# Reordering the tensor-engine stream of a fused depool and gated-linear-attention kernel: state, attention and key-value products interleaved with projections

A Trainium2 kernel in raw Bass, reviewed for correctness before it was run.

## The reference

~~~python
import numpy as np
import jax
import jax.numpy as jnp
def _softmax(x, axis=-1):
    return jax.nn.softmax(x, axis=axis)
def _gelu(x):
    return jax.nn.gelu(x, approximate=True)
def _silu(x):
    return jax.nn.silu(x)
def _sigmoid(x):
    return jax.nn.sigmoid(x)
def _layernorm(x, axis=-1, eps=1e-05):
    m = jnp.mean(x, axis=axis, keepdims=True)
    v = jnp.var(x, axis=axis, keepdims=True)
    return (x - m) / jnp.sqrt(v + eps)
def _scatter_add(tgt, idx, src, axis=0):
    return tgt.at[idx].add(src)
def _segment_sum(src, seg, n):
    return jax.ops.segment_sum(src, seg, n)
kernel_name = 'mk_xattn_ffn_d1_seqx_r2_7a6f9c'
def setup_inputs(seed: int=0):
    np.random.seed(seed)
    _w = jnp.asarray
    def _rec_inputs():
        import jax
        import jax.numpy as jnp
        _rk = jax.random.key(seed)
        x = -0.0003929 + 0.9999 * jax.random.normal(jax.random.fold_in(_rk, 1), (8, 1024, 512), jnp.float32)
        _lenS = 1024 - jax.random.randint(jax.random.fold_in(_rk, 7), (8,), 0, max(1, 1024 // 4) + 1, jnp.int32)
        _lenS2 = 1601 - jax.random.randint(jax.random.fold_in(_rk, 8), (8,), 0, max(1, 1601 // 4) + 1, jnp.int32)
        _ctx_2048P = jax.random.normal(jax.random.fold_in(_rk, 11), (8, 16, 1024), jnp.float32)
        _ctx_2048c = jax.random.dirichlet(jax.random.fold_in(_rk, 511), 0.3 * jnp.ones((16,), jnp.float32), (8, 1601))
        _ctx_2048t = jnp.einsum('bsk,bkd->bsd', _ctx_2048c, _ctx_2048P)
        _ctx_2048t = _ctx_2048t * jax.lax.rsqrt(jnp.mean(jnp.square(_ctx_2048t)) + 1e-12) * 0.953939
        ctx_2048 = 4.13588e-05 + 0.999923 * (_ctx_2048t + 0.3 * jax.random.normal(jax.random.fold_in(_rk, 611), (8, 1601, 1024), jnp.float32))
        _validS = jnp.arange(1024)[None, :] < _lenS[:, None]
        _validS2 = jnp.arange(1601)[None, :] < _lenS2[:, None]
        _causal = jnp.tril(jnp.ones((1024, 1024), dtype=bool))
        mask_BxS2_if0 = jnp.where(jnp.ones((8, 1601), dtype=bool), 4, 0).astype(jnp.int32)
        return (x, ctx_2048, mask_BxS2_if0)
    x, ctx_2048, mask_BxS2_if0 = _rec_inputs()
    def _L0_xattn_setup():
        import jax, jax.numpy as jnp
        import numpy as np
        B, L, P = (4, 2048, 512)
        D_MODEL = 512
        D_GLOBAL = 1024
        HEADDIM = 32
        EPSILON = 0.001
        RMS_EPS = 1e-05
        def rmsnorm(x, g, eps=RMS_EPS):
            var = jnp.mean(jnp.square(x), axis=-1, keepdims=True)
            return x * jax.lax.rsqrt(var + eps) * g
        def _hnet_depool(h, h_patch_full, patch_lens):
            h_patch = h_patch_full[..., :D_MODEL]
            bsz, plen = (h_patch.shape[0], h_patch.shape[1])
            seqlen = h.shape[1]
            logp = jnp.full((bsz, plen), -EPSILON, dtype=jnp.float32)
            bidx = jnp.cumsum(patch_lens, axis=1) - 1
            boundary_mask = jnp.zeros((bsz, seqlen), dtype=jnp.int32)
            boundary_mask = boundary_mask.at[jnp.arange(bsz)[:, None], bidx].set(1)
            dt = (-jnp.log(-jnp.expm1(logp))).astype(h_patch.dtype)
            x = h_patch / dt[..., None]
            n_heads = D_MODEL // HEADDIM
            A = -jnp.ones((n_heads,), dtype=jnp.float32)
            bcoef = jnp.exp(logp).astype(h_patch.dtype)
            x4 = x.reshape(bsz, plen, n_heads, HEADDIM)
            a = jnp.exp(dt[:, :, None] * A[None, None, :])
            u = (dt * bcoef)[:, :, None, None] * x4
            a_b = jnp.broadcast_to(a[..., None], u.shape)
            def comb(lft, rgt):
                aL, uL = lft
                aR, uR = rgt
                return (aL * aR, uL * aR + uR)
            _, s = jax.lax.associative_scan(comb, (a_b, u), axis=1)
            depool = s.reshape(bsz, plen, D_MODEL)
            plug = jnp.clip(jnp.cumsum(boundary_mask, axis=1) - 1, 0, plen - 1)
            depool_out = depool[jnp.arange(bsz)[:, None], plug]
            return depool_out + h
        key = jax.random.key(seed)
        k1, k2, k3, k4 = jax.random.split(key, 4)
        embeds = jax.random.normal(k1, (B, L, D_MODEL), dtype=jnp.float32)
        patch_embeds = jax.random.normal(k2, (B, P, D_GLOBAL), dtype=jnp.float32)
        patch_lens = jnp.full((B, P), L // P, dtype=jnp.int64)
        W_in = jax.random.normal(k3, (D_MODEL, D_MODEL), dtype=jnp.float32) * 0.02
        b_in = jnp.zeros((D_MODEL,), dtype=jnp.float32)
        g_res = jnp.ones((D_MODEL,), dtype=jnp.float32)
        g_init = jnp.ones((D_GLOBAL,), dtype=jnp.float32)
        return {'embeds': embeds, 'patch_embeds': patch_embeds, 'patch_lens': patch_lens, 'W_in': W_in, 'b_in': b_in, 'g_res': g_res, 'g_init': g_init}
    _L0_xattn_all = _L0_xattn_setup()
    _L0_xattn_in = {k: v for k, v in _L0_xattn_all.items() if k in ('W_in', 'b_in', 'g_res', 'g_init')}
    del _L0_xattn_all
    def _L0_ffn_setup():
        import jax, jax.numpy as jnp
        import numpy as np
        from jax import lax
        H, DK, DV, N_EXP, CHUNK = (8, 64, 64, 4, 64)
        LORA, GATE_LR = (64, 16)
        NORMALIZER = 16.0
        EPS = 1e-05
        def chunk_gla(q, k, v, gk, C=CHUNK):
            L, h, dk = q.shape
            dv = v.shape[-1]
            nc = L // C
            qc, kc, vc, gc = (t.reshape(nc, C, h, -1) for t in (q, k, v, gk))
            g = jnp.cumsum(gc, axis=1)
            g_last = g[:, -1]
            qg = qc * jnp.exp(g)
            kg = kc * jnp.exp(-g)
            A = jnp.einsum('cthd,cshd->chts', qg, kg)
            A = A * jnp.tril(jnp.ones((C, C), q.dtype))
            o_intra = jnp.einsum('chts,cshe->cthe', A, vc)
            k_out = kc * jnp.exp(g_last[:, None] - g)
            chunk_kv = jnp.einsum('cthd,cthe->chde', k_out, vc)
            decay = jnp.exp(g_last)
            def step(S, inp):
                kv, dec, qg_c = inp
                o_inter = jnp.einsum('thd,hde->the', qg_c, S)
                return (S * dec[..., None] + kv, o_inter)
            S0 = jnp.zeros((h, dk, dv), q.dtype)
            _, o_inter = lax.scan(step, S0, (chunk_kv, decay, qg))
            return (o_intra + o_inter).reshape(L, h, dv)
        key = jax.random.key(seed)
        ks = jax.random.split(key, 20)
        B, L, Dh = (1, 2048, 512)
        KD, VD = (H * DK, H * DV)
        w = lambda i, shape: jax.random.normal(ks[i], shape, jnp.float32) * 0.02
        return {'x': jax.random.normal(ks[0], (B, L, Dh), jnp.float32), 'Wq': w(1, (Dh, KD)), 'Wk': w(2, (Dh, KD)), 'Wv': w(3, (Dh, VD)), 'Wqa': w(4, (Dh, LORA)), 'Wqb': w(5, (LORA, KD)), 'Wka': w(6, (Dh, LORA)), 'Wkb': w(7, (LORA, KD)), 'Wg1a': w(8, (Dh, GATE_LR)), 'Wg1b': w(9, (GATE_LR, KD)), 'bg1': jnp.zeros((KD,), jnp.float32), 'Wg2a': w(10, (Dh, GATE_LR)), 'Wg2b': w(11, (GATE_LR, KD)), 'bg2': jnp.zeros((KD,), jnp.float32), 'We': w(12, (Dh, N_EXP)), 'Wga': w(13, (Dh, LORA)), 'Wgb': w(14, (LORA, VD)), 'norm_w': jnp.ones((DV,), jnp.float32), 'Wo': w(15, (VD, Dh))}
    _L0_ffn_all = _L0_ffn_setup()
    _L0_ffn_in = {k: v for k, v in _L0_ffn_all.items() if k in ('Wq', 'Wk', 'Wv', 'Wqa', 'Wqb', 'Wka', 'Wkb', 'Wg1a', 'Wg1b', 'bg1', 'Wg2a', 'Wg2b', 'bg2', 'We', 'Wga', 'Wgb', 'norm_w', 'Wo')}
    del _L0_ffn_all
    return {'x': x, 'ctx_2048': ctx_2048, 'mask_BxS2_if0': mask_BxS2_if0, 'L0_xattn_W_in': _L0_xattn_in['W_in'], 'L0_xattn_b_in': _L0_xattn_in['b_in'], 'L0_xattn_g_res': _L0_xattn_in['g_res'], 'L0_xattn_g_init': _L0_xattn_in['g_init'], 'L0_ffn_Wq': _L0_ffn_in['Wq'], 'L0_ffn_Wk': _L0_ffn_in['Wk'], 'L0_ffn_Wv': _L0_ffn_in['Wv'], 'L0_ffn_Wqa': _L0_ffn_in['Wqa'], 'L0_ffn_Wqb': _L0_ffn_in['Wqb'], 'L0_ffn_Wka': _L0_ffn_in['Wka'], 'L0_ffn_Wkb': _L0_ffn_in['Wkb'], 'L0_ffn_Wg1a': _L0_ffn_in['Wg1a'], 'L0_ffn_Wg1b': _L0_ffn_in['Wg1b'], 'L0_ffn_bg1': _L0_ffn_in['bg1'], 'L0_ffn_Wg2a': _L0_ffn_in['Wg2a'], 'L0_ffn_Wg2b': _L0_ffn_in['Wg2b'], 'L0_ffn_bg2': _L0_ffn_in['bg2'], 'L0_ffn_We': _L0_ffn_in['We'], 'L0_ffn_Wga': _L0_ffn_in['Wga'], 'L0_ffn_Wgb': _L0_ffn_in['Wgb'], 'L0_ffn_norm_w': _L0_ffn_in['norm_w'], 'L0_ffn_Wo': _L0_ffn_in['Wo']}
def reference(x, ctx_2048, mask_BxS2_if0, L0_xattn_W_in, L0_xattn_b_in, L0_xattn_g_res, L0_xattn_g_init, L0_ffn_Wq, L0_ffn_Wk, L0_ffn_Wv, L0_ffn_Wqa, L0_ffn_Wqb, L0_ffn_Wka, L0_ffn_Wkb, L0_ffn_Wg1a, L0_ffn_Wg1b, L0_ffn_bg1, L0_ffn_Wg2a, L0_ffn_Wg2b, L0_ffn_bg2, L0_ffn_We, L0_ffn_Wga, L0_ffn_Wgb, L0_ffn_norm_w, L0_ffn_Wo):
    import jax
    import jax.numpy as jnp
    def _L0_xattn_ref(embeds, patch_embeds, patch_lens, W_in, b_in, g_res, g_init):
        import jax, jax.numpy as jnp
        import numpy as np
        B, L, P = (4, 2048, 512)
        D_MODEL = 512
        D_GLOBAL = 1024
        HEADDIM = 32
        EPSILON = 0.001
        RMS_EPS = 1e-05
        def rmsnorm(x, g, eps=RMS_EPS):
            var = jnp.mean(jnp.square(x), axis=-1, keepdims=True)
            return x * jax.lax.rsqrt(var + eps) * g
        def _hnet_depool(h, h_patch_full, patch_lens):
            h_patch = h_patch_full[..., :D_MODEL]
            bsz, plen = (h_patch.shape[0], h_patch.shape[1])
            seqlen = h.shape[1]
            logp = jnp.full((bsz, plen), -EPSILON, dtype=jnp.float32)
            bidx = jnp.cumsum(patch_lens, axis=1) - 1
            boundary_mask = jnp.zeros((bsz, seqlen), dtype=jnp.int32)
            boundary_mask = boundary_mask.at[jnp.arange(bsz)[:, None], bidx].set(1)
            dt = (-jnp.log(-jnp.expm1(logp))).astype(h_patch.dtype)
            x = h_patch / dt[..., None]
            n_heads = D_MODEL // HEADDIM
            A = -jnp.ones((n_heads,), dtype=jnp.float32)
            bcoef = jnp.exp(logp).astype(h_patch.dtype)
            x4 = x.reshape(bsz, plen, n_heads, HEADDIM)
            a = jnp.exp(dt[:, :, None] * A[None, None, :])
            u = (dt * bcoef)[:, :, None, None] * x4
            a_b = jnp.broadcast_to(a[..., None], u.shape)
            def comb(lft, rgt):
                aL, uL = lft
                aR, uR = rgt
                return (aL * aR, uL * aR + uR)
            _, s = jax.lax.associative_scan(comb, (a_b, u), axis=1)
            depool = s.reshape(bsz, plen, D_MODEL)
            plug = jnp.clip(jnp.cumsum(boundary_mask, axis=1) - 1, 0, plen - 1)
            depool_out = depool[jnp.arange(bsz)[:, None], plug]
            return depool_out + h
        h = rmsnorm(embeds, g_res)
        h = jnp.einsum('bld,ed->ble', h, W_in) + b_in
        h_patch = rmsnorm(patch_embeds, g_init)
        return _hnet_depool(h, h_patch, patch_lens)
    def _L0_ffn_ref(x, Wq, Wk, Wv, Wqa, Wqb, Wka, Wkb, Wg1a, Wg1b, bg1, Wg2a, Wg2b, bg2, We, Wga, Wgb, norm_w, Wo):
        import jax, jax.numpy as jnp
        import numpy as np
        from jax import lax
        H, DK, DV, N_EXP, CHUNK = (8, 64, 64, 4, 64)
        LORA, GATE_LR = (64, 16)
        NORMALIZER = 16.0
        EPS = 1e-05
        def chunk_gla(q, k, v, gk, C=CHUNK):
            L, h, dk = q.shape
            dv = v.shape[-1]
            nc = L // C
            qc, kc, vc, gc = (t.reshape(nc, C, h, -1) for t in (q, k, v, gk))
            g = jnp.cumsum(gc, axis=1)
            g_last = g[:, -1]
            qg = qc * jnp.exp(g)
            kg = kc * jnp.exp(-g)
            A = jnp.einsum('cthd,cshd->chts', qg, kg)
            A = A * jnp.tril(jnp.ones((C, C), q.dtype))
            o_intra = jnp.einsum('chts,cshe->cthe', A, vc)
            k_out = kc * jnp.exp(g_last[:, None] - g)
            chunk_kv = jnp.einsum('cthd,cthe->chde', k_out, vc)
            decay = jnp.exp(g_last)
            def step(S, inp):
                kv, dec, qg_c = inp
                o_inter = jnp.einsum('thd,hde->the', qg_c, S)
                return (S * dec[..., None] + kv, o_inter)
            S0 = jnp.zeros((h, dk, dv), q.dtype)
            _, o_inter = lax.scan(step, S0, (chunk_kv, decay, qg))
            return (o_intra + o_inter).reshape(L, h, dv)
        B, L, Dh = x.shape
        scale = DK ** (-0.5)
        q1 = (x @ Wq).reshape(B, L, H, DK) * scale
        k1 = (x @ Wk).reshape(B, L, H, DK)
        v = (x @ Wv).reshape(B, L, H, DV)
        q2 = (x @ Wqa @ Wqb).reshape(B, L, H, DK) * scale
        k2 = jax.nn.softmax((x @ Wka @ Wkb).reshape(B, L, H, DK), axis=-1)
        gk1 = (jax.nn.log_sigmoid(x @ Wg1a @ Wg1b + bg1) / NORMALIZER).reshape(B, L, H, DK)
        gk2 = (jax.nn.log_sigmoid(x @ Wg2a @ Wg2b + bg2) / NORMALIZER).reshape(B, L, H, DK)
        e = jax.nn.softmax(x @ We, axis=-1)
        _, idx = lax.top_k(e, 1)
        mask = jax.nn.one_hot(idx, N_EXP, dtype=x.dtype).sum(-2)
        rw = e * mask
        fac = jnp.swapaxes(rw, 1, 2)[:, :, :, None, None]
        mfac = jnp.swapaxes(mask, 1, 2)[:, :, :, None, None]
        q_e = q2[:, None] * fac
        k_e = k2[:, None] * fac
        gk_e = gk2[:, None] * mfac
        gla_b = jax.vmap(chunk_gla)
        o_dense = gla_b(q1, k1, v, gk1)
        gla_be = jax.vmap(jax.vmap(chunk_gla, in_axes=(0, 0, None, 0)))
        o_sparse = gla_be(q_e, k_e, v, gk_e).sum(axis=1)
        o = o_dense + o_sparse
        g = (x @ Wga @ Wgb).reshape(B, L, H, DV)
        o = o * lax.rsqrt(jnp.mean(o * o, axis=-1, keepdims=True) + EPS) * norm_w
        o = o * (g * jax.nn.sigmoid(g))
        return o.reshape(B, L, H * DV) @ Wo
    x = x + _L0_xattn_ref(_layernorm(x, axis=-1), ctx_2048, mask_BxS2_if0, L0_xattn_W_in, L0_xattn_b_in, L0_xattn_g_res, L0_xattn_g_init)
    x = x + _L0_ffn_ref(_layernorm(x, axis=-1), L0_ffn_Wq, L0_ffn_Wk, L0_ffn_Wv, L0_ffn_Wqa, L0_ffn_Wqb, L0_ffn_Wka, L0_ffn_Wkb, L0_ffn_Wg1a, L0_ffn_Wg1b, L0_ffn_bg1, L0_ffn_Wg2a, L0_ffn_Wg2b, L0_ffn_bg2, L0_ffn_We, L0_ffn_Wga, L0_ffn_Wgb, L0_ffn_norm_w, L0_ffn_Wo)
    return x
_drawn_inputs = setup_inputs
def setup_inputs(seed=0):
    import zlib
    import numpy as np
    out = dict(_drawn_inputs(seed))
    spreads = {'L0_xattn_b_in': (0.0, 0.1),
     'L0_xattn_g_res': (1.0, 0.2),
     'L0_xattn_g_init': (1.0, 0.2),
     'L0_ffn_bg1': (0.0, 0.8),
     'L0_ffn_bg2': (0.0, 0.8),
     'L0_ffn_norm_w': (1.0, 0.6)}
    factors = {'L0_ffn_Wq': 5.019,
     'L0_ffn_Wk': 4.981,
     'L0_ffn_Wv': 5.046,
     'L0_ffn_Wqa': 8.0,
     'L0_ffn_Wqb': 8.0,
     'L0_ffn_Wka': 8.0,
     'L0_ffn_Wkb': 8.0,
     'L0_ffn_Wg1a': 8.0,
     'L0_ffn_Wg1b': 8.0,
     'L0_ffn_Wg2a': 8.0,
     'L0_ffn_Wg2b': 8.0,
     'L0_ffn_We': 8.0,
     'L0_ffn_Wga': 5.009,
     'L0_ffn_Wgb': 5.026,
     'L0_ffn_Wo': 5.047}
    for name, (base, spread) in spreads.items():
        noise = np.random.default_rng([zlib.crc32(name.encode()), seed]).standard_normal(out[name].shape)
        drawn = base * np.exp(spread * noise) if base else spread * noise
        out[name] = jnp.asarray(drawn.astype(out[name].dtype))
    for name, factor in factors.items():
        out[name] = (out[name] * factor).astype(out[name].dtype)
    return out
~~~

## The kernel before

This version passed the check below.

Parts that the change does not touch are left out, as marked.

~~~python
import math
from contextlib import ExitStack
import concourse.bass as bass
from concourse import mybir
ALU = mybir.AluOpType
ACT = mybir.ActivationFunctionType
AX = mybir.AxisListType
F32 = mybir.dt.float32
BF16 = mybir.dt.bfloat16
I32 = mybir.dt.int32
LOOP_FROM, UNROLL = 4, 2
P = 128
D = 512
KC = D // P
H, DK = 8, 64
PAIRS = H // 2
NE = 4
SLOTS = 1 + NE
LORA, GLR = 64, 16
LN_EPS = 1e-5
RMS_EPS = 1e-5
NORMALIZER = 16.0
SCALE = DK ** -0.5
LOGP = -0.001
B_COEF = math.exp(LOGP)
SELECTED = 12
SMALL = 5 + 5 + 5 + 2
LN_A = math.log(-math.expm1(LOGP))
def xattn_ffn(nc, x, ctx_in, lens, w_in, b_in, g_res, g_init, wq, wk, wv, wqa, wqb, wka, wkb,
              wg1a, wg1b, bg1, wg2a, wg2b, bg2, we, wga, wgb, norm_w, wo, out):
    B, S, _ = x.shape
    PLEN, DG = ctx_in.shape[1], ctx_in.shape[2]
    TB = S // P
    NT = B * TB
    LC = -(-PLEN // P)
    LCF = PLEN // P
    TAIL = PLEN - LCF * P
    NCOL = B * LC
# ... lines 39 to 42 left out
    with stack:
        def sb(name, shape, dt=F32):
            return stack.enter_context(nc.sbuf_tensor(name, shape, dt))
        def sem(name):
            return stack.enter_context(nc.semaphore(name))
        bank = [stack.enter_context(nc.psum_tensor(f"bank{i}", [P, D], F32)) for i in range(8)]
# ... lines 49 to 279 left out
        def _(pool):
# ... lines 281 to 291 left out
            g.memset(w_low[:, :, :], 0.0)
            g.memset(state[:, :, :, :], 0.0)
            g.memset(depool[:, 1, :], 0.0)
            g.iota(row_no[:, :], pattern=[[0, 1]], base=1, channel_multiplier=1,
                   allow_small_or_imprecise_dtypes=True)
            g.iota(rank[:, :], pattern=[[-1, NE]], base=NE, channel_multiplier=0,
                   allow_small_or_imprecise_dtypes=True)
            g.iota(thr, pattern=[[P, TB + 1]], base=0, channel_multiplier=0,
                   allow_small_or_imprecise_dtypes=True)
            g.iota(col_no, pattern=[[1, P]], base=0, channel_multiplier=0,
                   allow_small_or_imprecise_dtypes=True)
            g.iota(row_start, pattern=[[PLEN, B], [0, TB]], base=0, channel_multiplier=0,
                   allow_small_or_imprecise_dtypes=True).then_inc(s["consts_made"], 1)
            pool.wait_ge(s["consts_made"], 1)
            done = 0
# ... lines 307 to 331 left out
            def step(i, u):
                a, b, c = i, i - 1, i - 2
                pa, pb, pc = u, 1 - u, u
                if live(c):
                    at(pool, s["dec_kept"], c)
                    at(pool, s["state_made"], c - 1)
                    g.tensor_tensor(state[:, :, :, :], state[:, :, :, :],
                                    dec_first[:, pc, :, :].unsqueeze(3).to_broadcast([P, PAIRS, SLOTS, DK]),
                                    ALU.mult).then_inc(s["state_first"], 1)
                if live(a):
                    at(pool, s["x_var"], a)
# ... lines 343 to 350 left out
                if live(b):
                    if not live(a):
                        at(pool, s["x1_made"], b)
                        at(pool, s["res_made"], b - 2)
                    g.tensor_copy(x1_late[:, pb, :], x1[:, pb, :]).then_inc(s["x1_moved"], 1)
                if live(c):
                    for j, one, two in ((0, s["a1e_masked"], s["a2e_masked"]), (1, s["a1o_masked"], s["a2o_masked"])):
                        at(pool, one, c)
                        at(pool, two, c)
                        g.tensor_tensor(att1[:, j, :, :], att1[:, j, :, :], att2[:, j, :, :],
                                        ALU.add).then_inc(s["att_summed"], 1)
                if live(b):
                    at(pool, s["sig_made"], b)
                    at(pool, s["g_normed"], b)
                    at(pool, s["o_gated_made"], b - 2)
                    g.tensor_tensor(g_silu[:, pb, :], g_norm[:, :], sig[:, :], ALU.mult).then_inc(s["silu_made"], 1)
                if live(c):
                    at(pool, s["o_sq_made"], c)
                    at(pool, s["silu_made"], c)
                    g.tensor_tensor(o[:, :], o[:, :], g_silu[:, pc, :], ALU.mult).then_inc(s["o_gated_made"], 1)
                    at(pool, s["o_var_made"], c)
                    g.tensor_tensor(o_rs[:, :], o_var[:, :], minus_half[:, :], ALU.pow).then_inc(s["o_rs_made"], 1)
                if live(b):
                    at(pool, s["gt1_exped"], b)
                    at(pool, s["k1_copied"], b)
                    at(pool, s["kvd_made"], b - 2)
                    at(pool, s["k1_turned"], b - 1)
                    g.tensor_tensor(kt1[:, pb, :], k1[:, :], e1m[:, :], ALU.mult).then_inc(s["kt1_made"], 1)
                    at(pool, s["gt2_exped"], b)
                    at(pool, s["k2_exped"], b)
# ... lines 381 to 392 left out
                if live(c):
                    at(pool, s["state_added"], c)
                    g.tensor_tensor(state[:, :, :, :], state[:, :, :, :],
                                    dec[:, pc, 1, :, :].unsqueeze(3).to_broadcast([P, PAIRS, SLOTS, DK]),
                                    ALU.mult).then_inc(s["state_made"], 1)
            run(pool, step)
        @block.scalar
        def _(act):
            sc = nc.scalar
            sc.preload_act_table_set("natural_log_exp_and_others")
            sc.dma_start(g_res_s[:, :], g_res.rearrange("(c p) -> p c", p=P),
                         allow_slow_non_contiguous=True).then_inc(s["small_in"], 16)
            sc.dma_start(b_in_s[:, :], b_in.unsqueeze(0).to_broadcast([P, D])).then_inc(s["small_in"], 16)
            sc.dma_start(g_init_s[:, :], g_init[0:D].unsqueeze(0).to_broadcast([P, D])).then_inc(s["small_in"], 16)
            sc.dma_start(norm_s[:, :], norm_w.unsqueeze(0).to_broadcast([P, DK])).then_inc(s["small_in"], 16)
            sc.dma_start(we_s[:, :, :], we.rearrange("(c p) n -> p c n", p=P)).then_inc(s["small_in"], 16)
            act.wait_ge(s["consts_made"], 1)
# ... lines 410 to 416 left out
            def step(i, u):
                a, b, c = i, i - 1, i - 2
                pa, pb, pc = u, 1 - u, u
                if live(a):
                    moved(act, ctx_loaded, a, pa)
# ... lines 422 to 427 left out
                if live(a):
                    at(act, s["xhat_turned"], a)
                    at(act, s["w_made"], a - 1)
                    sc.copy(xhat_t[:, :, :], bank[0][:, :].rearrange("p (c t) -> p c t", c=KC)).then_inc(s["xhat_t_made"], 1)
                    at(act, s["dist_pos"], a)
                    at(act, s["dep_w_made"], a - 1)
# ... lines 434 to 436 left out
                if live(b):
# ... lines 438 to 441 left out
                    sc.activation(gate_l[:, 0, :], gate_l[:, 0, :], ACT.Exp).then_inc(z_exp[0], 1)
                    at(act, s["k1_made"], b)
                    at(act, s["kt1_made"], b - 1)
                    sc.copy(k1[:, :], bank[3][:, :]).then_inc(s["k1_copied"], 1)
# ... lines 446 to 481 left out
                if live(b):
                    at(act, s["v_made"], b)
                    at(act, s["kvd_made"], b - 1)
                    at(act, s["onehot_made"], b)
                    sc.copy(v[:, pb, :], bank[3][:, :])
                    for e in range(NE):
                        last = sc.mul(v_e[:, e, :], bank[3][:, :], onehot[:, e:e + 1])
                    last.then_inc(s["v_copied"], 1)
                    at(act, s["dec_made"], b)
                    at(act, s["state_made"], b - 2)
                    at(act, s["dec_kept"], b - 2)
                    dv = dec[:, pb, :, :, :].rearrange("p j a s -> p a j s")
                    sc.activation(dv[:, :, :, 0:1], bank[2][:, 0:2 * PAIRS].rearrange("p (a j s) -> p a j s", a=PAIRS, j=2),
                                  ACT.Exp)
                    for j in range(2):
                        last = sc.activation(dv[:, :, j, 1:SLOTS],
                                      bank[2][:, 8:8 + 2 * PAIRS * NE].rearrange("p (a j s) -> p a j s", a=PAIRS, j=2)[:, :, j, :],
                                      ACT.Exp)
                    last.then_inc(s["dec_exped"], 1)
                if live(c):
                    at(act, s["o_turned"], c)
                    at(act, s["y_made"], c - 1)
                    sc.copy(o_t[:, :, :], bank[6][:, :].rearrange("p (c t) -> p c t", c=KC)).then_inc(s["o_t_made"], 1)
                if live(b):
                    at(act, s["q1_turned"], b)
                    at(act, s["o_base_made"], b - 1)
                    sc.copy(q1_t[:, :, :], bank[3][:, :].rearrange("p (a t) -> p a t", a=PAIRS)).then_inc(s["q1_t_made"], 1)
                    at(act, s["k1_turned"], b)
                    sc.copy(k1_t[:, :, :], bank[4][:, :].rearrange("p (a t) -> p a t", a=PAIRS)).then_inc(s["k1_t_made"], 1)
                    at(act, s["q2_turned"], b)
                    sc.copy(q2_t[:, :, :], bank[5][:, :].rearrange("p (a t) -> p a t", a=PAIRS)).then_inc(s["q2_t_made"], 1)
                if live(a):
                    at(act, s["xn_turned"], a)
                    at(act, s["v_made"], a - 2)
                    sc.copy(xn_t[:, pa, :, :], bank[1][:, :].rearrange("p (c t) -> p c t", c=KC)).then_inc(s["xn_t_made"], 1)
                if live(b):
                    at(act, s["k2_turned"], b)
                    sc.copy(k2_t[:, :, :], bank[0][:, :].rearrange("p (a t) -> p a t", a=PAIRS)).then_inc(s["k2_t_made"], 1)
            run(act, step)
        @block.tensor
        def _(pe):
            te = nc.tensor
            mm = te.matmul
            pe.wait_ge(s["consts_selected"], SELECTED)
            pe.wait_ge(s["lens_float"], 1)
            te.transpose(bank[0][:, 0:NCOL], lens_f, ident[0:NCOL, 0:NCOL]).then_inc(s["lens_turned"], 1)
            pe.wait_ge(s["lens_turned"], 2)
            mm(bank[1][:, 0:NCOL], triu[:, :], lens_t, start=True, stop=True)
            mm(bank[2][:, 0:NCOL], ones[:, :], lens_t, start=True, stop=True).then_inc(s["lens_summed"], 1)
            for b in range(B):
                pe.wait_ge(s["hot_ready"], b + 1)
                for k in range(LC):
                    last = mm(bank[3][:, b * TB:(b + 1) * TB], lo_hot[b % 2][:, k, :], hi_hot[:, b * LC + k, :],
                              start=(k == 0), stop=(k == LC - 1))
                last.then_inc(s["hot_used"], 1)
            pe.wait_ge(s["counts_ready"], 1)
            mm(bank[4][:, 0:NT], ones[:, :], bound[:, 0:NT], start=True, stop=True).then_inc(s["totals_ready"], 1)
            pe.wait_ge(s["weights_in"], 16 * 5)
            pe.wait_ge(s["tables_ready"], 2)
# ... lines 541 to 545 left out
            pe.wait_ge(s["g_scaled"], 1)
            def rows(j):
                return slice(DK * j, DK * j + DK)
            def turn(bk, src):
                for k in range(KC):
                    last = te.transpose(bank[bk][:, k * P:(k + 1) * P], src[:, k * P:(k + 1) * P], ident[:, :])
                return last
            def product(bk, lhs_t, w):
                for k in range(KC):
                    last = mm(bank[bk][:, :], lhs_t[:, k, :], w[:, k, :], start=(k == 0), stop=(k == KC - 1))
                return last
            def step(i, u):
                a, b, c = i, i - 1, i - 2
                pa, pb, pc = u, 1 - u, u
                def attention(kt, qt, bk, pr):
                    for j in range(2):
                        last = mm(bank[bk + j][:, pr * P:(pr + 1) * P], kt[rows(j), pr, :], qt[rows(j), pr, :],
                                  start=True, stop=True)
                    return last
                if live(c):
                    at(pe, s["q1_t_made"], c)
                    at(pe, s["k1_t_made"], c)
                    for pr in range(PAIRS):
                        last = attention(k1_t, q1_t, 3, pr)
                    last.then_inc(s["a1_made"], 1)
                if live(b):
                    at(pe, s["xn_t_made"], b)
                    at(pe, s["res_made"], b - 2)
                    for h in range(2):
                        for k in range(KC):
                            last = mm(bank[2][:, h * P:(h + 1) * P], w_low[:, k, h * P:(h + 1) * P], xn_t[:, pb, k, :],
                                      start=(k == 0), stop=(k == KC - 1))
                    last.then_inc(s["low_made"], 1)
# ... lines 579 to 583 left out
                    at(pe, s["x1_made"], b)
                for k in range(KC):
                    if live(c):
                        last = attention(k2_t, q2_t, 5, k)
                        if k == KC - 1:
                            last.then_inc(s["a2_made"], 1)
                    if live(b):
                        last = mm(bank[7][:, 0:NE], xn_t[:, pb, k, :], we_s[:, k, :],
                                  start=(k == 0), stop=(k == KC - 1))
                        if k == KC - 1:
                            last.then_inc(s["logits_made"], 1)
                if live(a):
                    at(pe, s["xhat_made"], a)
                    at(pe, s["k2_t_made"], a - 2)
                    turn(0, xhat).then_inc(s["xhat_turned"], 1)
                    at(pe, s["tri_made"], a)
                    at(pe, s["xn_t_made"], a - 1)
                    mm(bank[1][:, 0:P], ones_b[:, :], tri_bound[:, :], start=True, stop=True).then_inc(s["cum_made"], 1)
                if live(b):
                    at(pe, s["l_read"], b)
                    product(7, xn_t[:, pb], wq_s).then_inc(s["q1_made"], 1)
                    at(pe, s["onehot_made"], b)
                    at(pe, s["dist_made"], b + 1)
                    te.transpose(bank[1][0:NE, P:2 * P], onehot[:, :], ident[:, :]).then_inc(s["hot_turned"], 1)
                    at(pe, s["low_copied"], b)
                    at(pe, s["xhat_t_made"], b + 1)
                    mm(bank[0][:, :], low[64:64 + GLR + 1, P:2 * P], w_up[64:64 + GLR + 1, 1, :],
                       start=True, stop=True).then_inc(z_made[0], 1)
                    mm(bank[2][:, :], low[0:LORA, P:2 * P], w_up[0:LORA, 1, :],
                       start=True, stop=True).then_inc(z_made[2], 1)
                    at(pe, s["a1e_masked"], b - 1)
                    product(3, xn_t[:, pb], wk_s).then_inc(s["k1_made"], 1)
                    at(pe, s["hot_t_made"], b)
                    mm(bank[1][:, 2 * P:3 * P], onehot_t[:, :], onehot_t[:, :], start=True, stop=True).then_inc(s["same_made"], 1)
                    at(pe, s["a1o_masked"], b - 1)
                    mm(bank[4][:, :], low[0:LORA, 0:P], w_up[0:LORA, 0, :], start=True, stop=True).then_inc(s["q2_made"], 1)
                    at(pe, s["a2e_masked"], b - 1)
                    mm(bank[5][:, :], low[64:P, 0:P], w_up[64:P, 0, :], start=True, stop=True).then_inc(s["k2_made"], 1)
                    at(pe, s["same_used"], b)
                    mm(bank[1][:, :], low[96:96 + GLR + 1, P:2 * P], w_up[96:96 + GLR + 1, 1, :],
                       start=True, stop=True).then_inc(z_made[1], 1)
                if live(c):
                    at(pe, s["a2o_masked"], c)
                    at(pe, s["state_first"], c)
                    def dense(j):
                        for pr in range(PAIRS):
                            hd = slice((2 * pr + j) * DK, (2 * pr + j + 1) * DK)
                            last = mm(bank[6][:, hd], q1_t[rows(j), pr, :], state[rows(j), pr, 0, :],
                               start=(j == 0 and pr == 0), stop=(j == 1), skip_group_check=True)
                        return last
                    def own(j):
                        pe.wait_ge(s["att_summed"], 2 * c + 1 + j)
                        for pr in range(PAIRS):
                            hd = slice((2 * pr + j) * DK, (2 * pr + j + 1) * DK)
                            mm(bank[6][:, hd], att1[:, j, pr, :], v[:, pc, hd],
                               start=False, stop=(j == 0), skip_group_check=True)
                    def routed(half, banks):
                        for n in range(2):
                            for j in range(2):
                                pr = 2 * half + n
                                last = mm(bank[banks[j]][:, n * NE * DK:(n + 1) * NE * DK], q2_t[rows(j), pr, :],
                                          state[rows(j), pr, 1:SLOTS, :], start=True, stop=True)
                        return last
                    dense(0).then_inc(s["o_even_made"], 1)
                    at(pe, s["q1_copied"], c + 1)
                    at(pe, s["k1_copied"], c + 1)
                    routed(0, (7, 3)).then_inc(s["o_half_made"], 1)
                    own(0)
                    own(1)
                    at(pe, s["q2_copied"], c + 1)
                    at(pe, s["k2_subbed"], c + 1)
                    routed(1, (4, 5)).then_inc(s["o_made"], 1)
                    at(pe, s["o_even_made"], c)
                    dense(1).then_inc(s["o_base_made"], 1)
                if live(b):
                    at(pe, l_made[0], b)
                    mm(bank[0][:, :], cum_mat[:, :], gate_l[:, 0, :], start=True, stop=True).then_inc(s["gt1_made"], 1)
                    at(pe, l_made[1], b)
                    mm(bank[1][:, :], cum_mat2[:, :], gate_l[:, 1, :], start=True, stop=True).then_inc(s["gt2_made"], 1)
                if live(b):
                    if live(c):
                        summed(pe, c, NE)
                    at(pe, s["k1_copied"], b)
                    at(pe, l_made[2], b)
                    at(pe, s["g_normed"], b)
                    for k in range(KC):
                        last = mm(bank[3][:, :], xn_t[:, pb, k, :], wv_s[:, k, :], start=(k == 0), stop=(k == KC - 1))
                        if k == KC - 1:
                            last.then_inc(s["v_made"], 1)
                        mm(bank[2][:, 2 * k:2 * k + 2], gate_l[:, 0, k * P:(k + 1) * P], half_z[:, :],
                           start=True, stop=True)
                        last = mm(bank[2][:, 8 + 8 * k:16 + 8 * k], gate_l[:, 1, k * P:(k + 1) * P],
                                  z2_half[:, :, :].rearrange("p j e -> p (j e)"), start=True, stop=True)
                    last.then_inc(s["dec_made"], 1)
                if live(c):
                    summed(pe, c)
                if live(a):
                    at(pe, s["dep_w_made"], a)
                    at(pe, s["dep_copied"], a - 1)
                    mm(bank[5][:, :], w_depool[:, :], ctx[:, pa, 0:D], start=True, stop=False)
                    mm(bank[5][:, :], w_carry[96:P, :], depool[96:P, 1 - pa, :], start=False, stop=True,
                       tile_position=(96, 0)).then_inc(s["dep_made"], 1)
                if live(c):
                    for bk, prs, made in ((4, (0, 1), s["kv0_made"]), (5, (2, 3), s["kv1_made"])):
                        if bk == 5:
                            at(pe, s["dep_copied"], c + 2)
                        for n, pr in enumerate(prs):
                            for j in range(2):
                                hd = slice((2 * pr + j) * DK, (2 * pr + j + 1) * DK)
                                last = mm(bank[bk][rows(j), n * NE * DK:(n + 1) * NE * DK], kt2[:, pc, hd],
                                          v_e[:, :, hd], start=True, stop=True)
                        last.then_inc(made, 1)
                    for pr in range(PAIRS):
                        for j in range(2):
                            hd = slice((2 * pr + j) * DK, (2 * pr + j + 1) * DK)
                            last = mm(bank[6][rows(j), pr * DK:(pr + 1) * DK], kt1[:, pc, hd], v[:, pc, hd],
                                      start=True, stop=True)
                    last.then_inc(s["kvd_made"], 1)
                if live(a):
                    at(pe, s["xhat_t_made"], a)
                    if not live(c):
                        at(pe, s["q1_copied"], a - 1)
                    product(7, xhat_t, w_in_s).then_inc(s["w_made"], 1)
                if live(c):
                    at(pe, s["o_n_made"], c)
                    at(pe, s["state_added"], c)
                    turn(6, o_n).then_inc(s["o_turned"], 1)
                if live(b):
                    at(pe, s["qt1_made"], b)
                    at(pe, s["v_copied"], b)
                    turn(3, e1p).then_inc(s["q1_turned"], 1)
                    at(pe, s["kt1_made"], b)
                    at(pe, s["kv0_added"], b - 1)
                    turn(4, kt1[:, pb]).then_inc(s["k1_turned"], 1)
                if live(c):
                    at(pe, s["o_t_made"], c)
                    at(pe, s["dec_exped"], c + 1)
                    product(2, o_t, wo_s).then_inc(s["y_made"], 1)
                if live(b):
                    at(pe, s["qt2_made"], b)
                    at(pe, s["dep_copied"], b + 1)
                    at(pe, s["kv1_added"], b - 1)
                    turn(5, e2p).then_inc(s["q2_turned"], 1)
                if live(a):
                    at(pe, s["xn_made"], a)
                    at(pe, s["gt2_exped"], a - 1)
                    turn(1, xn).then_inc(s["xn_turned"], 1)
                if live(b):
                    at(pe, s["kt2_made"], b)
                    at(pe, s["gt1_exped"], b)
                    turn(0, kt2[:, pb]).then_inc(s["k2_turned"], 1)
            run(pe, step)
        @block.vector
        def _(dve):
# ... lines 738 to 750 left out
            def by_batch(ap):
                return ap[:, 0:B * LCF].rearrange("p (b c) -> p b c", b=B), ap[:, B * LCF:NCOL].unsqueeze(2)
            for dst, bk in ((ends, 1), (totals, 2)):
                full, tail = by_batch(bank[bk])
# ... lines 755 to 790 left out
            for k in range(KC):
                last = ve.tensor_scalar(w_in_s[:, k, :], bank[4 + k][:, :], g_res_s[:, k:k + 1], None, ALU.mult)
            last.then_inc(s["g_scaled"], 1)
            def step(i, u):
                a, b, c = i, i - 1, i - 2
                pa, pb, pc = u, 1 - u, u
                if live(a):
                    moved(dve, x_in, a, pa)
# ... lines 799 to 813 left out
                    at(dve, s["q2_made"], b - 1)
                    at(dve, s["k2_made"], b - 1)
                    ve.tensor_copy(low[:, 0:P], bank[2][:, 0:P])
                    ve.tensor_scalar(low[:, P:2 * P], bank[2][:, P:2 * P], bias_rows[:, 0:1], None,
                                     ALU.add).then_inc(s["low_copied"], 1)
                if live(a):
                    at(dve, s["a_rs"], a)
                    at(dve, s["xhat_turned"], a - 1)
                    ve.tensor_scalar(xhat[:, :], xs[:, pa, :], mv[:, 0:1], rs_a[:, 0:1], ALU.subtract,
                                     ALU.mult).then_inc(s["xhat_made"], 1)
                if live(b):
                    logits = bank[7][:, 0:NE]
                    at(dve, s["logits_made"], b)
                    ve.tensor_reduce(l_max[:, :], logits, AX.X, ALU.max).then_inc(s["l_max_made"], 1)
                    at(dve, s["l_max_made"], b)
                    at(dve, s["l_exp_made"], b - 1)
                    ve.tensor_scalar(l_sub[:, :], logits, l_max[:, 0:1], None, ALU.subtract).then_inc(s["l_sub_made"], 1)
                    ve.scalar_tensor_tensor(l_rank[:, :], logits, l_max[:, 0:1], rank[:, :], ALU.is_equal,
                                            ALU.mult).then_inc(s["l_read"], 1)
                if live(b):
                    at(dve, s["l_read"], b)
                    ve.tensor_reduce(l_best[:, :], l_rank[:, :], AX.X, ALU.max).then_inc(s["l_best_made"], 1)
                tri = triu[:, :].unsqueeze(1).to_broadcast([P, PAIRS, P])
                if live(c):
                    at(dve, s["o_base_made"], c - 1)
                    at(dve, s["a1_made"], c)
                    for j, masked in ((0, s["a1e_masked"]), (1, s["a1o_masked"])):
                        ve.tensor_tensor(att1[:, j, :, :], bank[3 + j][:, :].rearrange("p (a t) -> p a t", a=PAIRS),
                                         tri, ALU.mult).then_inc(masked, 1)
                if live(b):
                    at(dve, s["l_best_made"], b)
                    at(dve, s["v_copied"], b - 1)
                    at(dve, s["hot_turned"], b - 1)
                    ve.tensor_scalar(onehot_late[:, pb, :], l_rank[:, :], l_best[:, 0:1], None, ALU.is_equal)
                    ve.tensor_scalar(onehot[:, :], l_rank[:, :], l_best[:, 0:1], None, ALU.is_equal).then_inc(s["onehot_made"], 1)
                if live(a):
                    at(dve, s["cum_made"], a)
                    at(dve, s["carry_made"], a - 1)
                    at(dve, s["past_made"], a - 1)
                    ve.tensor_scalar(dist[:, :], bank[1][:, 0:P], unstarted[:, bass.ds(a, 1)], row_no[:, 0:1], ALU.max,
                                     ALU.subtract).then_inc(s["dist_made"], 1)
                if live(c):
                    same = mask2[:, pc, :].unsqueeze(1).to_broadcast([P, PAIRS, P])
                    at(dve, s["a2_made"], c)
                    for j, masked in ((0, s["a2e_masked"]), (1, s["a2o_masked"])):
                        ve.tensor_tensor(att2[:, j, :, :], bank[5 + j][:, :].rearrange("p (a t) -> p a t", a=PAIRS),
                                         same, ALU.mult).then_inc(masked, 1)
                if live(a):
                    at(dve, s["dist_made"], a)
# ... lines 863 to 882 left out
                if live(b):
                    at(dve, s["same_made"], b)
                    at(dve, s["a2o_masked"], b - 2)
                    at(dve, s["gt2_made"], b - 1)
                    ve.tensor_tensor(mask2[:, pb, :], bank[1][:, 2 * P:3 * P], triu[:, :], ALU.mult)
                    ve.tensor_tensor(cum_mat2[:, :], bank[1][:, 2 * P:3 * P], cum_mat[:, :], ALU.mult).then_inc(s["same_used"], 1)
                    at(dve, s["dec_made"], b - 1)
# ... lines 890 to 900 left out
                if live(b):
# ... lines 902 to 911 left out
                    for j in (0, 2, 1):
                        at(dve, z_ln[j], b)
                        ve.scalar_tensor_tensor(gate_l[:, j, :], bank[j][:, :], -1.0, gate_l[:, j, :], ALU.mult,
                                                ALU.max).then_inc(l_made[j], 1)
                for half, banks, made in ((0, (7, 3), s["o_half_made"]), (1, (4, 5), s["o_made"])):
                    if live(c):
                        at(dve, s["o_n_made"], c - 1)
                        at(dve, made, c)
                        for e in range(NE):
                            if e > 0:
                                summed(dve, c, NE * half + e)
                            for j, bk in enumerate(banks):
                                part = o[:, :].rearrange("p (a j d) -> p a j d", a=PAIRS, j=2)[
                                    :, 2 * half:2 * half + 2, j, :]
                                one = bank[bk][:, :].rearrange("p (a e d) -> p a e d", a=2, e=NE)[:, :, e, :]
                                if e == 0:
                                    last = ve.tensor_scalar(part, one, onehot_late[:, pc, e:e + 1], None, ALU.mult)
                                else:
                                    last = ve.scalar_tensor_tensor(part, one, onehot_late[:, pc, e:e + 1], part,
                                                                   ALU.mult, ALU.add)
                            last.then_inc(s["o_sum"], 1)
                    if half == 0 and live(b):
                        at(dve, s["silu_made"], b - 1)
                        ve.tensor_tensor(heads(g_norm[:, :]), heads(bank[2][:, :]),
                                         norm_s[:, :].unsqueeze(1).to_broadcast([P, H, DK]), ALU.mult).then_inc(s["g_normed"], 1)
                if live(c):
                    at(dve, s["o_base_made"], c)
                    summed(dve, c, 2 * NE)
                    ve.tensor_tensor(o[:, :], o[:, :], bank[6][:, :], ALU.add).then_inc(s["o_sum"], 1)
# ... lines 941 to 955 left out
                if live(c):
# ... lines 957 to 960 left out
                    at(dve, s["o_rs_made"], c - 1)
                    ve.tensor_scalar(o_var[:, :], o_ss[:, :], 1.0 / DK, LN_EPS, ALU.mult, ALU.add).then_inc(s["o_var_made"], 1)
                    at(dve, s["kv0_made"], c)
                    kept = state[:, 0:2, 1:SLOTS, :]
                    ve.tensor_tensor(kept, kept, bank[4][:, :].rearrange("p (a e d) -> p a e d", a=2, e=NE),
                                     ALU.add).then_inc(s["kv0_added"], 1)
                    at(dve, s["kv1_made"], c)
                    kept = state[:, 2:4, 1:SLOTS, :]
                    ve.tensor_tensor(kept, kept, bank[5][:, :].rearrange("p (a e d) -> p a e d", a=2, e=NE),
                                     ALU.add).then_inc(s["kv1_added"], 1)
                    at(dve, s["kvd_made"], c)
                    kept = state[:, :, 0, :]
                    ve.tensor_tensor(kept, kept, bank[6][:, 0:PAIRS * DK].rearrange("p (a d) -> p a d", a=PAIRS),
                                     ALU.add).then_inc(s["state_added"], 1)
                    at(dve, s["o_gated_made"], c)
# ... lines 976 to 979 left out
                if live(b):
                    at(dve, s["dec_exped"], b)
                    at(dve, s["state_first"], b - 2)
                    ve.tensor_scalar(dec_first[:, pb, :, :], dec[:, pb, 0, :, :], keep[:, bass.ds(b, 1)], None,
                                     ALU.mult).then_inc(s["dec_kept"], 1)
                    at(dve, s["k2d_made"], b)
                    at(dve, s["k2_faced"], b)
                    at(dve, s["kv1_made"], b - 2)
                    ve.tensor_tensor(heads(kt2[:, pb, :]), heads(e2m[:, :]), over_heads(k2_fac[:, :]),
                                     ALU.mult).then_inc(s["kt2_made"], 1)
                if live(a):
                    at(dve, s["w_made"], a)
                    at(dve, s["resid_made"], a)
                    at(dve, s["x1_moved"], a - 2)
# ... lines 994 to 1007 left out
                if live(c):
                    at(dve, s["y_made"], c)
                    at(dve, s["x1_moved"], c)
                    moved(dve, res_out, c - 2, pc)
                    ve.tensor_tensor(res[:, pc, :], bank[2][:, :], x1_late[:, pc, :], ALU.add).then_inc(s["res_made"], 1)
            run(dve, step)
_INS = ['x', 'ctx_2048', 'mask_BxS2_if0', 'L0_xattn_W_in', 'L0_xattn_b_in', 'L0_xattn_g_res', 'L0_xattn_g_init',
# ... lines 1015 to 1017 left out
def kernel(**inputs):
    import numpy as np
    import concourse.bacc as bacc
    from concourse.bass_utils import run_bass_kernel_spmd
    nc = bacc.Bacc("TRN2", target_bir_lowering=False, num_devices=1)
    arrays, args = {}, []
    for name in _INS:
        a = np.ascontiguousarray(inputs[name])
        arrays[f"in_{name}"] = a
        args.append(nc.dram_tensor(f"in_{name}", a.shape, mybir.dt.from_np(a.dtype), kind="ExternalInput").ap())
    out = nc.dram_tensor("out", inputs["x"].shape, F32, kind="ExternalOutput").ap()
    xattn_ffn(nc, *args, out)
    r = run_bass_kernel_spmd(nc, [arrays], core_ids=[0])
    return r.results[0]["out"]
~~~

## The change

The change spreads the matmuls of tile `c` that accumulate the dense output in bank 6 among the projections of tile `b`, instead of issuing them as one block afterwards. The even-head state product runs between two gate products, the attention-times-value products alternate with the K-chunks of the key projection, and the odd-head state product runs before the `k2` projection. The dense key-value update in the same way alternates with the K-chunks of the `w_in` projection. As `routed(1)` now ends the output block, the two waits that guard reuse of its operands move from `o_base_made` to `o_made`.

~~~diff
--- before.py
+++ after.py
@@ -503,9 +503,9 @@
                     at(act, s["y_made"], c - 1)
                     sc.copy(o_t[:, :, :], bank[6][:, :].rearrange("p (c t) -> p c t", c=KC)).then_inc(s["o_t_made"], 1)
                 if live(b):
                     at(act, s["q1_turned"], b)
-                    at(act, s["o_base_made"], b - 1)
+                    at(act, s["o_made"], b - 1)
                     sc.copy(q1_t[:, :, :], bank[3][:, :].rearrange("p (a t) -> p a t", a=PAIRS)).then_inc(s["q1_t_made"], 1)
                     at(act, s["k1_turned"], b)
                     sc.copy(k1_t[:, :, :], bank[4][:, :].rearrange("p (a t) -> p a t", a=PAIRS)).then_inc(s["k1_t_made"], 1)
                     at(act, s["q2_turned"], b)
@@ -604,58 +604,68 @@
                     product(7, xn_t[:, pb], wq_s).then_inc(s["q1_made"], 1)
                     at(pe, s["onehot_made"], b)
                     at(pe, s["dist_made"], b + 1)
                     te.transpose(bank[1][0:NE, P:2 * P], onehot[:, :], ident[:, :]).then_inc(s["hot_turned"], 1)
+                def head_cols(pr, j):
+                    return slice((2 * pr + j) * DK, (2 * pr + j + 1) * DK)
+                def dense(j):
+                    for pr in range(PAIRS):
+                        last = mm(bank[6][:, head_cols(pr, j)], q1_t[rows(j), pr, :], state[rows(j), pr, 0, :],
+                                  start=(j == 0 and pr == 0), stop=(j == 1), skip_group_check=True)
+                    return last
+                def own(pr, j):
+                    mm(bank[6][:, head_cols(pr, j)], att1[:, j, pr, :], v[:, pc, head_cols(pr, j)],
+                       start=False, stop=(j == 0), skip_group_check=True)
+                def routed(half, banks):
+                    for pr in (2 * half, 2 * half + 1):
+                        for j in range(2):
+                            last = mm(bank[banks[j]][:, (pr % 2) * NE * DK:(pr % 2 + 1) * NE * DK], q2_t[rows(j), pr, :],
+                                      state[rows(j), pr, 1:SLOTS, :], start=True, stop=True)
+                    return last
+                if live(b):
                     at(pe, s["low_copied"], b)
                     at(pe, s["xhat_t_made"], b + 1)
                     mm(bank[0][:, :], low[64:64 + GLR + 1, P:2 * P], w_up[64:64 + GLR + 1, 1, :],
                        start=True, stop=True).then_inc(z_made[0], 1)
+                if live(c):
+                    at(pe, s["a2o_masked"], c)
+                    at(pe, s["state_first"], c)
+                    dense(0).then_inc(s["o_even_made"], 1)
+                if live(b):
                     mm(bank[2][:, :], low[0:LORA, P:2 * P], w_up[0:LORA, 1, :],
                        start=True, stop=True).then_inc(z_made[2], 1)
                     at(pe, s["a1e_masked"], b - 1)
-                    product(3, xn_t[:, pb], wk_s).then_inc(s["k1_made"], 1)
+                for k in range(KC):
+                    if live(b):
+                        last = mm(bank[3][:, :], xn_t[:, pb, k, :], wk_s[:, k, :], start=(k == 0), stop=(k == KC - 1))
+                        if k == KC - 1:
+                            last.then_inc(s["k1_made"], 1)
+                    if live(c):
+                        if k % 2 == 0:
+                            pe.wait_ge(s["att_summed"], 2 * c + 1 + k // 2)
+                        own(2 * (k % 2), k // 2)
+                        own(2 * (k % 2) + 1, k // 2)
+                if live(b):
                     at(pe, s["hot_t_made"], b)
                     mm(bank[1][:, 2 * P:3 * P], onehot_t[:, :], onehot_t[:, :], start=True, stop=True).then_inc(s["same_made"], 1)
                     at(pe, s["a1o_masked"], b - 1)
                     mm(bank[4][:, :], low[0:LORA, 0:P], w_up[0:LORA, 0, :], start=True, stop=True).then_inc(s["q2_made"], 1)
+                if live(c):
+                    at(pe, s["o_even_made"], c)
+                    dense(1).then_inc(s["o_base_made"], 1)
+                if live(b):
                     at(pe, s["a2e_masked"], b - 1)
                     mm(bank[5][:, :], low[64:P, 0:P], w_up[64:P, 0, :], start=True, stop=True).then_inc(s["k2_made"], 1)
                     at(pe, s["same_used"], b)
                     mm(bank[1][:, :], low[96:96 + GLR + 1, P:2 * P], w_up[96:96 + GLR + 1, 1, :],
                        start=True, stop=True).then_inc(z_made[1], 1)
                 if live(c):
-                    at(pe, s["a2o_masked"], c)
-                    at(pe, s["state_first"], c)
-                    def dense(j):
-                        for pr in range(PAIRS):
-                            hd = slice((2 * pr + j) * DK, (2 * pr + j + 1) * DK)
-                            last = mm(bank[6][:, hd], q1_t[rows(j), pr, :], state[rows(j), pr, 0, :],
-                               start=(j == 0 and pr == 0), stop=(j == 1), skip_group_check=True)
-                        return last
-                    def own(j):
-                        pe.wait_ge(s["att_summed"], 2 * c + 1 + j)
-                        for pr in range(PAIRS):
-                            hd = slice((2 * pr + j) * DK, (2 * pr + j + 1) * DK)
-                            mm(bank[6][:, hd], att1[:, j, pr, :], v[:, pc, hd],
-                               start=False, stop=(j == 0), skip_group_check=True)
-                    def routed(half, banks):
-                        for n in range(2):
-                            for j in range(2):
-                                pr = 2 * half + n
-                                last = mm(bank[banks[j]][:, n * NE * DK:(n + 1) * NE * DK], q2_t[rows(j), pr, :],
-                                          state[rows(j), pr, 1:SLOTS, :], start=True, stop=True)
-                        return last
-                    dense(0).then_inc(s["o_even_made"], 1)
                     at(pe, s["q1_copied"], c + 1)
                     at(pe, s["k1_copied"], c + 1)
                     routed(0, (7, 3)).then_inc(s["o_half_made"], 1)
-                    own(0)
-                    own(1)
                     at(pe, s["q2_copied"], c + 1)
                     at(pe, s["k2_subbed"], c + 1)
                     routed(1, (4, 5)).then_inc(s["o_made"], 1)
-                    at(pe, s["o_even_made"], c)
-                    dense(1).then_inc(s["o_base_made"], 1)
                 if live(b):
                     at(pe, l_made[0], b)
                     mm(bank[0][:, :], cum_mat[:, :], gate_l[:, 0, :], start=True, stop=True).then_inc(s["gt1_made"], 1)
                     at(pe, l_made[1], b)
@@ -692,19 +702,23 @@
                                 hd = slice((2 * pr + j) * DK, (2 * pr + j + 1) * DK)
                                 last = mm(bank[bk][rows(j), n * NE * DK:(n + 1) * NE * DK], kt2[:, pc, hd],
                                           v_e[:, :, hd], start=True, stop=True)
                         last.then_inc(made, 1)
-                    for pr in range(PAIRS):
-                        for j in range(2):
-                            hd = slice((2 * pr + j) * DK, (2 * pr + j + 1) * DK)
-                            last = mm(bank[6][rows(j), pr * DK:(pr + 1) * DK], kt1[:, pc, hd], v[:, pc, hd],
-                                      start=True, stop=True)
-                    last.then_inc(s["kvd_made"], 1)
                 if live(a):
                     at(pe, s["xhat_t_made"], a)
                     if not live(c):
                         at(pe, s["q1_copied"], a - 1)
-                    product(7, xhat_t, w_in_s).then_inc(s["w_made"], 1)
+                for k in range(KC):
+                    if live(a):
+                        last = mm(bank[7][:, :], xhat_t[:, k, :], w_in_s[:, k, :], start=(k == 0), stop=(k == KC - 1))
+                        if k == KC - 1:
+                            last.then_inc(s["w_made"], 1)
+                    if live(c):
+                        for j in range(2):
+                            last = mm(bank[6][rows(j), k * DK:(k + 1) * DK], kt1[:, pc, head_cols(k, j)],
+                                      v[:, pc, head_cols(k, j)], start=True, stop=True)
+                        if k == KC - 1:
+                            last.then_inc(s["kvd_made"], 1)
                 if live(c):
                     at(pe, s["o_n_made"], c)
                     at(pe, s["state_added"], c)
                     turn(6, o_n).then_inc(s["o_turned"], 1)
@@ -834,9 +848,9 @@
                     at(dve, s["l_read"], b)
                     ve.tensor_reduce(l_best[:, :], l_rank[:, :], AX.X, ALU.max).then_inc(s["l_best_made"], 1)
                 tri = triu[:, :].unsqueeze(1).to_broadcast([P, PAIRS, P])
                 if live(c):
-                    at(dve, s["o_base_made"], c - 1)
+                    at(dve, s["o_made"], c - 1)
                     at(dve, s["a1_made"], c)
                     for j, masked in ((0, s["a1e_masked"]), (1, s["a1o_masked"])):
                         ve.tensor_tensor(att1[:, j, :, :], bank[3 + j][:, :].rearrange("p (a t) -> p a t", a=PAIRS),
                                          tri, ALU.mult).then_inc(masked, 1)
~~~

## The check

The check is the build for the chip, then a run in the instruction-level simulator with its race detector on. The run must end, and the outputs must be finite and agree with the reference within bounds. The ways it can end:

A. it passes
B. a data race: two accesses to the same memory (SBUF, PSUM or DRAM) that nothing orders, a PSUM bank conflict among them
C. a semaphore race: a wait that different increments can meet, or an increment or clear that is not ordered with a wait and can change what the wait sees
D. deadlock or hang: instructions wait on each other for ever, whether the build finds the cycle, the simulator stops, or the run times out
E. NaN or inf turns up in an output or on the way
F. wrong values: finite, but they differ from the reference by more than the check allows
G. a read of memory that was never written or still holds another tile's data, or an access out of bounds
H. the build refuses the kernel: no space, an operand or instruction that the hardware rules do not allow, or a check of the builder such as low-precision accumulation
I. the chip stops the program with an error

## The review, before the run

The tensor engine's program order changes in two regions, so the questions are bank 6, operand reuse, and whether the earlier waits can close a cycle.

**Bank 6 entry.** `attention(k2_t, q2_t, 5, k)` writes banks 5 and 6, and the vector engine masks them into `att2`. `dense(0)` still follows `at(pe, s["a2o_masked"], c)`. The previous `o_t` copy out of bank 6 was awaited through `o_t_made` one step earlier. Safe.

**Accumulation flags.** Only `dense(0)` with `pr == 0` has `start=True`; it clears the whole bank's bits. The other even columns then overwrite, and `own(pr, 0)` adds. `own(pr, 1)` overwrites clear columns and `dense(1)` adds. The calls over k are (0,0),(1,0),(2,0),(3,0),(0,1),(1,1),(2,1),(3,1) as (pr, j), so all eight heads occur once. The matmuls placed in between go to banks 2, 3, 1 and 4, so no other `start` touches bank 6.

**Row tiles.** placeholder The Trainium skill's PSUM page says such writes may not overlap. `at(pe, s["o_even_made"], c)` still precedes `dense(1)`.

**Counts.** The waits on `att_summed` are 2c+1 at k=0 and 2c+2 at k=2; the pool engine adds two per tile, even heads first. `o_made` rises once per tile, so `at(..., o_made, b - 1)` and `at(..., o_made, c - 1)` are ordinary tile waits.

**Bank 6 exit.** `o_base_made` is on the last `dense(1)` matmul, after every `own`. The vector add of bank 6 waits for it. The key-value products into bank 6 still follow `summed(pe, c)`, and `turn(6, o_n)` still waits for `state_added`.

**Operand reuse.**
- `q1_t` and `q2_t`: all their readers precede the `o_made` increment, and the `q1_turned` and `q2_turned` waits come later still.
- `att1`, `att2`: `own` waits for the pool sum and precedes `o_made`, which the vector engine awaits before rewriting them.
- `state`: additions wait for `kv0_made`, `kv1_made` and `kvd_made`, all issued after `dense` and `routed`.
- `v`, `v_e`, `kt1`: guarded by `kvd_made`, still issued after both `kv` blocks.
- `xhat_t`: guarded by `w_made`.

**Other banks.** Bank 3 still waits for `a1e_masked` before `wk` and `k1_copied` before `routed`. Bank 7 is covered by `summed`, or by `q1_copied` when tile `c` is not live. The tile-`b` products keep their relative order. `w_made` and `kvd_made` swap, and the visible consumers wait for each by name.

**Deadlock.** The tensor engine now needs `a2o_masked`, `state_first` and `att_summed` before `k1_made`. Before the `att2` masks, the vector engine needs from the tensor engine `low_made`, `logits_made`, `a1_made`, `cum_made` and `a2_made`, all issued earlier, plus results of the previous step. The pool engine makes `state_first` first, from `dec_kept` of the previous step. Its sums follow the `x_var` work and the `x1` copy, neither of which shows a wait on `k1` or a later product. The key-value products gain a wait on `xhat_t_made`, already met before `z_made[0]` when tile `b` is live.

**Prologue and drain.** With `c` not live the loops reduce to the plain products; with only `c` live the same waits remain. `head_cols` is defined at step level, so the later loop sees it. Shapes, dtypes and arithmetic order are unchanged.

**Least trusted place.** An omitted line might use `o_base_made` as a sign that `routed` has finished, which is no longer true. The two visible uses of that kind were both moved to `o_made`, and bank readers wait for `o_half_made` or `o_made` directly.

Chances: A 87%, B 5%, C 1%, D 3%, E 0.5%, F 2%, G 0.5%, H 0.7%, I 0.3%.

Forecast: A

## The result

The version passed the check.

## Which parts matter

Each of these was run through the same check:

- the change without its part at lines 626 to 652 (from `at(pe, s["a2o_masked"], c)`) of the kernel before: failed with a data race ("PsumBankConflict: PSUM bank conflict (core 0): PE WRITE(bank6) and the earlier PE WRITE(bank6) both use PSUM bank 6, partitions 0-31, and nothing orders them: the earlier instruction is PE instruction #273 and engine PE is only synchronized with PE instructions through #268. PSUM collision: two Tensor Engine matmuls from different row tiles (stationary operands at SBUF partitions 64 and 0, tiling mode 64x128) write the same PSUM bank quadrant (partitions 0-127 and 0-127) without ordering. The PE array runs different row tiles of one tiling mode concurren")
- the change without its part at lines 706 to 838 (from `product(7, xhat_t, w_in_s).then_inc(s["w_made"], 1)`) of the kernel before: deadlocked ("DeadlockException: Deadlock detected! / simulate(): machine quiescent with 6 timeline(s) still parked — deadlock: /   core 0 I-138: parked on SemWait { wait: SyncWait { sync_type: semaphore, id: 232, ant_name: Some("res_made"), wait_mode: sem_ge_imm, wait_value: Some(1), wait_reg: None }, receive_overhead_ns: 0 }")

## Why

The pass rests on each bank-6 write being issued exactly once, and on one wait inside the tensor engine's own stream.

**Row tiles in bank 6.** `dense(0)` reads `q1_t` and `state` at partitions 0–63 and `dense(1)` at 64–127, and both write bank 6. The rewrite moves them apart but keeps `at(pe, s["o_even_made"], c)` before `dense(1)`.

The first cut-down run shows how strictly this is checked. It keeps lines 626 to 652 of the old block, without the old `dense(1)`, beside the new code, so a second `dense(0)` follows the new `dense(1)`. The waits between them are `a2e_masked`, `same_used`, `a2o_masked` and `state_first`. None of them waits for `dense(1)`, whose increment is `o_base_made`. The run failed with a PsumBankConflict on bank 6, "stationary operands at SBUF partitions 64 and 0", which fits this pair. Dropping the `o_even_made` wait should expose the mirror pair; not run.

**Accumulation.** Within the output accumulation, only the matmul with `start=(j == 0 and pr == 0)` clears bank 6's written bits. The eight `own(pr, j)` calls cover four pairs with j=0 and then four with j=1. The other matmuls between `dense(0)` and `dense(1)` go to banks 2, 3, 1 and 4, so no other `start` clears bank 6's bits in that stretch. A second `start` in that bank would let a later matmul overwrite a partial sum; not run.

**Attention sums.** `own` waits for `2 * c + 1 + k // 2` at k=0 and k=2. The pool engine raises `att_summed` twice per tile, j=0 first, so even heads need one sum and odd heads two.

**Key-value products.** The old loop that raised `kvd_made` is gone, and the new one is interleaved with the `w_in` product. The second cut-down run keeps `product(7, xhat_t, w_in_s)` in place of the new loop while the old loop stays deleted, so nothing raises `kvd_made`.

- On the vector engine, `at(dve, s["kvd_made"], c)` comes before the `state_added` increment, and the `res_made` increment comes later still.
- On the tensor engine, `at(pe, s["state_added"], c)` comes before `turn(6, o_n)` and `product(2, o_t, wo_s)`.

The vector engine therefore waits for an increment that no instruction makes, and the tensor engine waits for the vector engine. The tool reported a wait on `res_made` at 1, which lies downstream of both.

**Moved waits.** `routed(1)` now follows `dense(1)`, so `o_base_made` no longer says that `q2_t` is free; `o_made` does. The code also has a second order. The vector engine waits for `o_made` in its summing loop, before it raises `kv1_added`. The tensor engine awaits that before `turn(5, e2p)`, and the scalar engine awaits `q2_turned` before it rewrites `q2_t`. The vector engine's own moved wait is likewise already met in its previous step.

**Not settled.** No run isolates the scalar engine's moved wait. The second cut also restores the vector engine's old wait, but the missing `kvd_made` hides any effect of that. No run shows whether either move was needed. Speed was not measured.

## On a chip

The pass leaves open whether the row-tile ordering of bank 6 holds on hardware. The Trainium skill's "PSUM — Partial Sum Buffer" reports that two unordered TensorE writes from different row tiles of one tiling mode into one bank and quadrant raise an error at four or more columns per matmul and give silently wrong sums at one or two. No chip run is shown.

## The review in hindsight

The review was right. The step that decided it was the row-tile paragraph: `dense(0)` and `dense(1)` use different row tiles and write one bank, and it saw that `at(pe, s["o_even_made"], c)` still precedes `dense(1)`. The first cut-down run failed on this kind of pair.

The count of the eight `own(pr, j)` calls, and the remark that no other `start` touches bank 6, closed the wrong-value path through bank 6's accumulation.

One real gap is small. The review named both the new loop and `kvd_made`, but never stated that deleting the old key-value loop depends on adding the new one, which the second cut-down run shows. It also rested the operand reuse mainly on `o_made` and named the `q2_turned` wait without tracing what it orders. The path through `kv1_added` and `q2_turned` already orders the rewrite of `q2_t`, and the vector engine's earlier wait on `o_made` already orders that of `att1`.

## What to carry to other kernels

When a block of matmuls is moved within one engine's stream, check that every old issue is gone and every new one is present. A duplicate here raced in a PSUM bank, and a missing one left a semaphore that nobody raised. When accumulating matmuls are interleaved with others, confirm that no other `start` lands in the same bank and that each column receives each of its terms once.
